# A change to a kernel

A Trainium2 kernel in raw Bass. Each change is traced through the code before it is run; then its result is given, and at the end why.

## The inputs

From the reference program:

~~~python
kernel_name = 'mk_prb_d1_jaxref_r4_e74d09'
~~~

The reference program's inputs, by name, type and shape:

~~~text
L0_attn_x: float32 [4, 2048, 256]
L0_attn_Wq: float32 [256, 256]
L0_attn_bq: float32 [256]
L0_attn_Wk: float32 [256, 256]
L0_attn_bk: float32 [256]
L0_attn_Wv: float32 [256, 256]
L0_attn_bv: float32 [256]
L0_attn_Wo: float32 [256, 256]
L0_attn_bo: float32 [256]
L0_ffn_k0: bool [512, 1024]
L0_ffn_k1: bool [1024, 1024]
L0_ffn_k2: bool [1024, 256]
L0_ffn_s0: float32 []
L0_ffn_s1: float32 []
L0_ffn_s2: float32 []
~~~

## The kernel

This version passes the check below. Parts that the changes do not touch are left out, as marked.

~~~python
from contextlib import ExitStack
import numpy as np
import concourse.bass as bass
from concourse import mybir
ALU = mybir.AluOpType
ACT = mybir.ActivationFunctionType
AX = mybir.AxisListType
F32 = mybir.dt.float32
F32R = mybir.dt.float32r
BF16 = mybir.dt.bfloat16
U8 = mybir.dt.uint8
I32 = mybir.dt.int32
P = 128
B, N, D, H = 4, 2048, 256, 16
DH = D // H
T = B * N
G = B * H
F = 1024
C = 512
NC = T // C
CB = N // C
TT = C // P
DT = D // P
FT = F // P
KT = N // P
PARTS = 2
AUG = 3 * DH
ROWS = AUG + PARTS
EPS = 1e-5
PART_BUFS = 4
FFN_WEIGHTS_AT = 4
COLUMNS = [CB // 2 * (r % 2) + r // 2 for r in range(CB)]
HALF = DH // 2
SCALE = 1.0 / float(np.sqrt(np.float32(D)))
SAFE = 40.0
THETA = 10000.0
HEADS = 4
PASSES = G // HEADS
STEPS = HEADS * KT
PBUF = 4
FFN_FROM = 2
PIECES = 4
SUMS = 2 * FT
FIRST, SECOND, THIRD = range(3)
GROUPS = (FT // 2, FT // 2, 1)
GROUPS_PER_PASS = sum(GROUPS)
BURSTS = (2, 1, 2, 2, 1) * 2
ROUNDS = [(KT * j + sum(BURSTS[:n]), BURSTS[n]) for j in range(HEADS) for n in range(len(BURSTS))]
PROJECT_AT = (3 * len(BURSTS) + 1, 3 * len(BURSTS) + 4)
VISITS_PER_ROUND = ((4, 2, 2), (3, 3, 2), (6, 5, 5))
K_LAST = FT - 2
def stage_parts(layer):
    if layer < THIRD:
        return [(0, k, low) for k in range((DT, FT)[layer]) for low in range(2)]
    return [(t, k, low) for ks in (range(K_LAST), range(K_LAST, FT)) for t in range(TT // 2) for k in ks for low in range(2)]
def visits():
    out = []
    for layer in (FIRST, SECOND, THIRD):
        parts = [(layer, group, stage, *part) for group in range(GROUPS[layer]) for stage in range(2) for part in stage_parts(layer)]
        while parts:
            for count in VISITS_PER_ROUND[layer]:
                out.append(parts[:count])
                parts = parts[count:]
    return out
def first_of(layer, stage, part):
    return part == stage_parts(layer)[0]
def last_of(layer, stage, part):
    return part == stage_parts(layer)[-1]
def rounds():
    left, out, ends = visits(), [], []
    for at, (first, count) in enumerate(ROUNDS):
        n = 3 if count == 2 else 0
        out.append(left[:n])
        ends.append([(layer, group) for visit in left[:n] for layer, group, stage, *part in visit
                     if stage == 1 and last_of(layer, stage, tuple(part))])
        left = left[n:]
    assert not left
    return out, ends
VISITS, ENDS = rounds()
def number_of(i, layer, group):
    return GROUPS_PER_PASS * i + sum(GROUPS[:layer]) + group
def ahead(b, r, n):
    return (b, r + n) if r + n < CB else (b + 1, r + n - CB)
def exists(last_batch, r, n):
    return not last_batch or r + n < CB
def prepare(nc, a, w, scratch):
    ctx = ExitStack()
    with ctx:
        def sb(name, shape, dt):
            return ctx.enter_context(nc.sbuf_tensor(name, shape, dt))
        def sem(name):
            return ctx.enter_context(nc.semaphore(name))
# ... lines 93 to 95 left out
        eps = sb("eps", [P, 1], F32)
        minus_one = sb("minus_one", [P, 1], F32)
        std = sb("std", [P, 2, TT], F32)
        rstd = sb("rstd", [P, 2, TT], F32)
        shift_ln = sb("shift_ln", [P, 2, TT], F32)
        xn = sb("xn", [P, 2, TT, D], F32)
        x_hi = sb("xn_hi", [P, 2, DT, C], F32R)
        x_lo = sb("xn_lo", [P, 2, DT, C], F32R)
        cos = sb("cos", [P, N], F32)
        sin = sb("sin", [P, N], F32)
        wqk = sb("wqk", [P, 2, DT, D], F32)
        wqk_hi = sb("wqk_hi", [P, 2, DT, 2, P], F32R)
        wqk_lo = sb("wqk_lo", [P, 2, DT, 2, P], F32R)
# ... lines 109 to 120 left out
        norms = sb("norms", [P, C], F32)
        v_sb = sb("v_sb", [P, 2, H, TT, DH], F32)
        k0 = sb("k0", [P, 2 * DT, F], U8)
        k1 = sb("k1", [P, FT, F], U8)
# ... lines 125 to 140 left out
        ps_t = ctx.enter_context(nc.psum_tensor("ps_t", [P, DT, C], F32))
        ps_p = ctx.enter_context(nc.psum_tensor("ps_p", [P, 2, 2, C], F32))
        ps_n = ctx.enter_context(nc.psum_tensor("ps_n", [2 * 32, C], F32))
        ps_v = ctx.enter_context(nc.psum_tensor("ps_v", [P, TT // 2, D], F32))
# ... lines 145 to 156 left out
        w_split = sem("w_split")
        signs_ready = sem("signs_ready")
        d0_ready = sem("d0_ready")
        xn_ready = sem("xn_ready")
        xn_turned = sem("xn_turned")
        x_high = sem("x_high")
        x_split = sem("x_split")
        x_stored = [sem(f"x_stored{u}") for u in range(2)]
        proj_ready = sem("proj_ready")
        square_ready = sem("square_ready")
        products_ready = sem("products_ready")
        v_done = sem("v_done")
        v_ready = sem("v_ready")
        v_stored = [sem(f"v_stored{u}") for u in range(2)]
        norm_done = sem("norm_done")
        norm_used = sem("norm_used")
# ... lines 173 to 182 left out
        zero_ready = sem("zero_ready")
        fill_ready = sem("fill_ready")
        fill_stored = sem("fill_stored")
        x_c = a["x"].rearrange("b (r t p) d -> (b r) p t d", p=P, t=TT)
        q_out = scratch["q"].rearrange("(a m) (b p) (r n) -> b m r p a n", m=2, p=P, n=C)
        k_out = scratch["k"].rearrange("(a m) (b p) (r n) -> b m r p a n", m=2, p=P, n=C)
        hi_out = scratch["xn_hi"].rearrange("c (k p) n -> c p k n", p=P)
        lo_out = scratch["xn_lo"].rearrange("c (k p) n -> c p k n", p=P)
        v_out = scratch["v"].rearrange("(b h) p (r t) d -> b r p h (t d)", b=B, r=CB)
        of_pairs = wqk[:].rearrange("p n k (m two) -> p n k m two", two=2)
        block = ctx.enter_context(nc.Block())
        def here(c):
            return slice((c % CB) * C, (c % CB + 1) * C)
        @block.sync
        def _(sp):
# ... lines 198 to 209 left out
            sp.dma_start(k1[:], a["k1"].rearrange("(k p) n -> p k n", p=P)).then_inc(ffn_loaded, 16)
            sp.dma_start(k2[:], a["k2"].rearrange("(k p) n -> p k n", p=P)).then_inc(ffn_loaded, 16)
            sp.wait_ge(zero_ready, 1)
            sp.dma_start(scratch["shift"][1], fill[:].bitcast(F32)).then_inc(fill_stored, 16)
            def store_x(c):
                u = c % 2
                sp.wait_ge(x_split, c + 1)
                sp.dma_start(hi_out[c], x_hi[:, u].bitcast(F32)).then_inc(x_stored[u], 16)
                sp.dma_start(lo_out[c], x_lo[:, u].bitcast(F32)).then_inc(x_stored[u], 16)
            def store_parts(n):
                b, r, j = n // (4 * CB), n // 4 % CB, n % 4
                u = n % PART_BUFS
                sp.wait_ge(parts_ready, n + 1)
                to = q_out[b, j, COLUMNS[r]] if j < 2 else k_out[b, j % 2, r]
                sp.dma_start(to, parts[:, u].bitcast(F32)).then_inc(parts_stored[u], 16)
            store_x(0)
            for c in range(NC):
                if c > 0:
                    store_parts(4 * c - 2)
                    store_parts(4 * c - 1)
                if c + 1 < NC:
                    store_x(c + 1)
                store_parts(4 * c)
                store_parts(4 * c + 1)
                sp.wait_ge(v_ready, 2 * c + 2)
                sp.dma_start(v_out[c // CB, c % CB], v_sb[:, c % 2].rearrange("p h t d -> p h (t d)")).then_inc(v_stored[c % 2], 16)
            store_parts(4 * NC - 2)
            store_parts(4 * NC - 1)
            sp.wait_ge(fill_ready, 2)
            sp.dma_start(scratch["shift"][0], fill[:].bitcast(F32)).then_inc(fill_stored, 16)
            sp.wait_ge(fill_stored, 32)
            for u in range(2):
                sp.wait_ge(x_stored[u], 32 * (NC // 2))
                sp.wait_ge(v_stored[u], 16 * (NC // 2))
            for u in range(PART_BUFS):
                sp.wait_ge(parts_stored[u], 16 * (4 * NC // PART_BUFS))
        @block.scalar
        def _(act):
            def load_x(c):
                act.dma_start(x_chunk[:, c % 2], x_c[c]).then_inc(chunk_loaded[c % 2], 16)
            def deviation(c):
                u = c % 2
                act.wait_ge(var_ready, c + 1)
                nc.scalar.activation(std[:, u], moments[:, u, :, 1], ACT.Sqrt, bias=eps[:, 0:1]).then_inc(std_ready, 1)
            def normalise(c):
                u = c % 2
                act.wait_ge(ln_ready, c + 1)
                if c >= 2:
                    act.wait_ge(xn_turned, c - 1)
                for t in range(TT):
                    last = nc.scalar.activation(xn[:, u, t], x_chunk[:, u, t], ACT.Identity,
                                                bias=shift_ln[:, u, t:t + 1], scale=rstd[:, u, t:t + 1])
                last.then_inc(xn_ready, 1)
                if c + 2 < NC:
                    act.wait_ge(xn_ready, c + 1)
                    load_x(c + 2)
            def high(c):
                u = c % 2
                act.wait_ge(xn_turned, c + 1)
                if c >= 2:
                    act.wait_ge(x_stored[u], 32 * (c // 2))
                nc.scalar.activation(x_hi[:, u].rearrange("p k n -> p (k n)"), ps_t[:].rearrange("p k n -> p (k n)"),
                                     ACT.Copy).then_inc(x_high, 1)
            def part(n):
                c, j, u = n // 4, n % 4, n % PART_BUFS
                act.wait_ge(turn_done, n + 1)
                if j == 0 and c >= 2:
                    act.wait_ge(norm_done, c - 1)
                nc.scalar.activation(square[:, c % 2, j], turned[:, n % 3], ACT.Square).then_inc(square_ready, 1)
                if n >= PART_BUFS:
                    act.wait_ge(parts_stored[u], 16 * (n // PART_BUFS))
                nc.scalar.activation(parts[:, u, 0], turned[:, n % 3], ACT.Copy).then_inc(part_high, 1)
            def values(c, half):
                u = c % 2
                act.wait_ge(v_done, 2 * c + half + 1)
                if c >= 2 and half == 0:
                    act.wait_ge(v_stored[u], 16 * (c // 2))
                t = slice(half * TT // 2, (half + 1) * TT // 2)
                nc.scalar.activation(v_sb[:, u, :, t].rearrange("p h t d -> p t h d"), ps_v[:].rearrange("p t (h d) -> p t h d", d=DH),
                                     ACT.Copy).then_inc(v_ready, 1)
            def ffn_weights(r):
                if r == 0:
                    act.wait_ge(d0_ready, 1)
                    act.wait_ge(signs_ready, 1)
                    act.wait_ge(ffn_loaded, 16 * 6)
                if r < DT:
                    nc.scalar.activation(w["w0"][:, r], d0[:, r], ACT.Copy, scale=sign[:, 0:1])
                nc.scalar.activation(w["w1"][:, r], k1[:, r], ACT.Identity, bias=sign_n[:, 1:2], scale=sign2[:, 1:2])
                nc.scalar.activation(w["w2"][:, r], k2[:, r], ACT.Identity, bias=minus_one[:, 0:1], scale=2.0)
            load_x(0)
            load_x(1)
            deviation(0)
            normalise(0)
            high(0)
            deviation(1)
            normalise(1)
            deviation(2)
            act.wait_ge(weights_loaded, 16 * 6)
            for c in range(NC):
                if c > 0:
                    part(4 * c - 2)
                    part(4 * c - 1)
                if c + 1 < NC:
                    high(c + 1)
                values(c, 0)
                part(4 * c)
                if c + 2 < NC:
                    normalise(c + 2)
                part(4 * c + 1)
                if c + 3 < NC:
                    deviation(c + 3)
                if FFN_WEIGHTS_AT <= c < FFN_WEIGHTS_AT + FT:
                    ffn_weights(c - FFN_WEIGHTS_AT)
                values(c, 1)
            part(4 * NC - 2)
            part(4 * NC - 1)
            act.wait_ge(bound2_ready, 1)
            nc.scalar.activation(bound[:], bound2[:], ACT.Sqrt).then_inc(bound_ready, 1)
        @block.tensor
        def _(pe):
            def turn(c):
                u = c % 2
                pe.wait_ge(xn_ready, c + 1)
                if c > 0:
                    pe.wait_ge(x_split, c)
                for t in range(TT):
                    for k in range(DT):
                        last = nc.tensor.transpose(ps_t[:, k, t * P:(t + 1) * P], xn[:, u, t, k * P:(k + 1) * P], ident[:])
                last.then_inc(xn_turned, 1)
            def project(n):
                c, of = n // 2, n % 2
                u = c % 2
                if n == 0:
                    pe.wait_ge(w_split, 1)
                if of == 0:
                    pe.wait_ge(x_split, c + 1)
                if n >= 2:
                    pe.wait_ge(products_ready, 2 * n - 2)
                for m in range(2):
                    for k in range(DT):
                        w_hi, w_lo = wqk_hi[:, of, k, m], wqk_lo[:, of, k, m]
                        to = ps_p[:, n % 2, m]
                        nc.tensor.matmul(to, w_hi, x_hi[:, u, k], start=(k == 0), stop=False)
                        nc.tensor.matmul(to, w_hi, x_lo[:, u, k], start=False, stop=False)
                        last = nc.tensor.matmul(to, w_lo, x_hi[:, u, k], start=False, stop=(k == DT - 1))
                last.then_inc(proj_ready, 1)
            def values(c, half):
                u = c % 2
                if 2 * c + half > 0:
                    pe.wait_ge(v_ready, 2 * c + half)
                for n in range(TT // 2):
                    t = half * TT // 2 + n
                    at = slice(t * P, (t + 1) * P)
                    for k in range(DT):
                        nc.tensor.matmul(ps_v[:, n], x_hi[:, u, k, at], wv_hi[:, k], start=(k == 0), stop=False)
                        nc.tensor.matmul(ps_v[:, n], x_hi[:, u, k, at], wv_lo[:, k], start=False, stop=False)
                        last = nc.tensor.matmul(ps_v[:, n], x_lo[:, u, k, at], wv_hi[:, k], start=False, stop=(k == DT - 1))
                last.then_inc(v_done, 1)
            def lengths(c):
                pe.wait_ge(square_ready, 4 * c + 4)
                if c == 0:
                    pe.wait_ge(consts_ready, 1)
                else:
                    pe.wait_ge(norm_used, c)
                for j in range(4):
                    rows = slice(32 * (j // 2), 32 * (j // 2 + 1))
                    last = nc.tensor.matmul(ps_n[rows], per_head[:], square[:, c % 2, j], start=(j % 2 == 0), stop=(j % 2 == 1))
                last.then_inc(norm_done, 1)
# ... lines 378 to 389 left out
            pe.wait_ge(worst_ready, 1)
            nc.tensor.transpose(ps_t[0:1, 0, 0:P], worst[:], ident[:]).then_inc(worst_turned, 1)
            pe.wait_ge(bound_ready, 1)
            nc.tensor.matmul(ps_t[0:G, 1, 0:1], ones[:], bound[:], start=True, stop=True).then_inc(bound_spread, 1)
        @block.gpsimd
        def _(pool):
            pool.wait_ge(weights_loaded, 16 * 6)
            pool.wait_ge(w_high, 1)
            for m in range(2):
                for n in range(2):
                    nc.gpsimd.tensor_tensor(wqk_lo[:, n, :, m], of_pairs[:, n, :, :, m], wqk_hi[:, n, :, m].bitcast(F32), ALU.subtract)
            nc.gpsimd.tensor_tensor(wv_lo[:], wv[:], wv_hi[:].bitcast(F32), ALU.subtract).then_inc(w_split, 1)
            def low(n):
                pool.wait_ge(part_high, n + 1)
                p = parts[:, n % PART_BUFS]
                nc.gpsimd.tensor_tensor(p[:, 1], turned[:, n % 3], p[:, 0].bitcast(F32), ALU.subtract).then_inc(parts_ready, 1)
            for n in range(4 * NC):
                u = n % 2
                pool.wait_ge(products_ready, n + 1)
                if n >= 3:
                    pool.wait_ge(parts_ready, n - 2)
                nc.gpsimd.tensor_tensor(turned[:, n % 3], by_cos[:, u], by_sin[:, u], ALU.add if n % 2 else ALU.subtract).then_inc(turn_done, 1)
                if n > 0:
                    low(n - 1)
            low(4 * NC - 1)
        @block.vector
        def _(dve):
            steps = [0]
            def done(ins, on=None):
                steps[0] += 1
                ins.then_inc(bound_step, 1)
                dve.wait_ge(bound_step, steps[0])
            def sums(c):
                u = c % 2
                dve.wait_ge(chunk_loaded[u], 16 * (c // 2 + 1))
                for t in range(TT):
                    last = nc.vector.bn_stats(stats[:, u, t], x_chunk[:, u, t])
                last.then_inc(stat_done, 1)
                dve.wait_ge(stat_done, c + 1)
                for t in range(TT):
                    last = nc.vector.bn_aggr(moments[:, u, t], stats[:, u, t])
                last.then_inc(var_ready, 1)
            def factors(c):
                u = c % 2
                dve.wait_ge(std_ready, c + 1)
                nc.vector.reciprocal(rstd[:, u], std[:, u]).then_inc(rstd_done, 1)
                dve.wait_ge(rstd_done, c + 1)
                nc.vector.scalar_tensor_tensor(out=shift_ln[:, u], in0=moments[:, u, :, 0], scalar=-1.0, in1=rstd[:, u],
                                               op0=ALU.mult, op1=ALU.mult).then_inc(ln_ready, 1)
            def products(n):
                c, pair, out, u = n // 4, n // 2, n % 2, n % 2
                if out == 0:
                    dve.wait_ge(proj_ready, pair + 1)
                if n >= 2:
                    dve.wait_ge(turn_done, n - 1)
                of = pair % 2
                nc.vector.scalar_tensor_tensor(out=by_cos[:, u], in0=ps_p[:, of, out], scalar=bqk[:, of, out:out + 1], in1=cos[:, here(c)],
                                               op0=ALU.add, op1=ALU.mult)
                nc.vector.scalar_tensor_tensor(out=by_sin[:, u], in0=ps_p[:, of, 1 - out], scalar=bqk[:, of, 1 - out:2 - out], in1=sin[:, here(c)],
                                               op0=ALU.add, op1=ALU.mult).then_inc(products_ready, 1)
            def low(c):
                u = c % 2
                dve.wait_ge(x_high, c + 1)
                nc.vector.tensor_tensor(x_lo[:, u].rearrange("p k n -> p (k n)"), ps_t[:].rearrange("p k n -> p (k n)"),
                                        x_hi[:, u].rearrange("p k n -> p (k n)").bitcast(F32), ALU.subtract).then_inc(x_split, 1)
            def keep_norms(c):
                dve.wait_ge(norm_done, c + 1)
                if c > 0:
                    dve.wait_ge(norm_used, c)
                nc.vector.tensor_tensor(norms[0:2 * 32], norms[0:2 * 32], ps_n[:], ALU.max).then_inc(norm_used, 1)
            def bound_scores():
                dve.wait_ge(norm_used, NC)
                nc.vector.tensor_reduce(worst[:], norms[:], AX.X, ALU.max).then_inc(worst_ready, 1)
                dve.wait_ge(worst_turned, 1)
                done(nc.vector.tensor_copy(worst_row[:], ps_t[0:1, 0, 0:P]))
                done(nc.vector.tensor_tensor(prod[:], worst_row[:, 0:32], worst_row[:, 32:2 * 32], ALU.mult))
                nc.vector.tensor_reduce(bound2[:], prod[:], AX.X, ALU.max).then_inc(bound2_ready, 1)
                dve.wait_ge(bound2_ready, 1)
                nc.vector.tensor_scalar(w["loose"][:], bound2[:], (SAFE / SCALE) ** 2, 0.0, ALU.is_le, ALU.is_equal).then_inc(fill_ready, 1)
            def spread_bound():
                dve.wait_ge(bound_spread, 1)
                done(nc.vector.tensor_scalar(bcol[:], ps_t[0:G, 1, 0:1], -1.0, None, ALU.mult))
                dve.wait_ge(fill_stored, 16)
                nc.vector.tensor_scalar(fill[:], fill[:].bitcast(F32), bcol[:, 0:1], None, ALU.add).then_inc(fill_ready, 1)
# ... lines 474 to 492 left out
            for c in range(NC):
# ... lines 494 to 505 left out
                if c == 1:
                    dve.wait_ge(ffn_loaded, 16 * 6)
                    nc.vector.tensor_tensor(d0[:], k0[:, 0:DT], k0[:, DT:2 * DT], ALU.subtract).then_inc(d0_ready, 1)
                    done(nc.vector.tensor_scalar(sign2[:], s_in[:], 0.0, 2.0, ALU.is_ge, ALU.mult))
                    done(nc.vector.tensor_scalar(sign[:], sign2[:], -1.0, None, ALU.add))
# ... lines 511 to 518 left out
def maxima(nc, w, scratch):
    ctx = ExitStack()
    with ctx:
        def sb(name, shape, dt):
            return ctx.enter_context(nc.sbuf_tensor(name, shape, dt))
        def sem(name):
            return ctx.enter_context(nc.semaphore(name))
# ... lines 526 to 529 left out
        ps = ctx.enter_context(nc.psum_tensor("ps_max", [P, 2, N], F32))
# ... lines 531 to 539 left out
        def _(sp):
            loose = sp.value_load(w["loose"][0:1, 0:1], min_val=0, max_val=1)
            with sp.If(loose > 0):
                with sp.Fori(0, G) as g:
                    sp.wait_ge(scores_ready, KT * g + KT)
                    k_head, q_head = heads_of(scratch)
                    sp.dma_start(k_rows[0:2 * DH, :].bitcast(F32), k_head[g]).then_inc(rows_loaded, 16)
                    sp.dma_start(k_rows[2 * DH:AUG, :].bitcast(F32), k_head[g, 0:2]).then_inc(rows_loaded, 16)
                    sp.dma_start(q_rows[0:DH, :].bitcast(F32), q_head[g, 0:2]).then_inc(rows_loaded, 16)
                    sp.dma_start(q_rows[DH:2 * DH, :].bitcast(F32), q_head[g, 0:2]).then_inc(rows_loaded, 16)
                    sp.dma_start(q_rows[2 * DH:AUG, :].bitcast(F32), q_head[g, 2:4]).then_inc(rows_loaded, 16)
                    sp.wait_ge(shift_ready, g + 1)
                    for n in range(PARTS):
# ... lines 553 to 555 left out
        def _(pe):
            loose = pe.value_load(w["loose"][0:1, 0:1], min_val=0, max_val=1)
            with pe.If(loose > 0):
                pe.sem_inc(scores_ready, KT)
                with pe.Fori(0, G) as g:
                    pe.wait_ge(rows_loaded, 16 * 5 * g + 16 * 5)
                    for t in range(KT):
                        pe.wait_ge(scores_used, KT * g + (t + 1))
                        for c in range(CB):
                            last = nc.tensor.matmul(ps[:, t % 2, c * C:(c + 1) * C], q_rows[:, t * P:(t + 1) * P],
                                                    k_rows[:, c * C:(c + 1) * C], start=True, stop=True)
                        last.then_inc(scores_ready, 1)
                pe.wait_ge(scores_used, KT * G + 2)
        @block.vector
        def _(dve):
            loose = dve.value_load(w["loose"][0:1, 0:1], min_val=0, max_val=1)
            with dve.If(loose > 0):
                dve.sem_inc(scores_used, 2)
                dve.sem_inc(shift_stored, 16 * PARTS)
                with dve.Fori(0, G) as g:
                    for t in range(KT):
                        dve.wait_ge(scores_ready, KT * g + (KT + t + 1))
                        nc.vector.tensor_reduce(least[:, t:t + 1], ps[:, t % 2], AX.X, ALU.max, negate=True).then_inc(scores_used, 1)
                    dve.wait_ge(scores_used, KT * g + (KT + 2))
                    dve.wait_ge(shift_stored, 16 * PARTS * g + 16 * PARTS)
                    nc.vector.tensor_copy(parts[:, 0], least[:]).then_inc(split_step, 1)
                    dve.wait_ge(split_step, g + 1)
                    nc.vector.tensor_tensor(parts[:, 1], least[:], parts[:, 0].bitcast(F32), ALU.subtract).then_inc(shift_ready, 1)
GROUP_ROWS = P // 2
LOADS = 2 * (2 + 4)
def heads_of(scratch):
    return (scratch[name].rearrange("am (g e) n -> g am e n", e=HALF) for name in ("k", "q"))
def load_rows(sp, scratch, g, q_rows, k_rows, loaded):
    k_head, q_head = heads_of(scratch)
    shift = scratch["shift"].rearrange("a g (w n) -> g w a n", w=2)
    q_flat = q_rows.rearrange("p h n -> p (h n)")
    for w in range(2):
        at = GROUP_ROWS * w
        here = slice(w * N // 2, (w + 1) * N // 2)
        sp.dma_start(k_rows[at:at + 2 * DH, :].bitcast(F32), k_head[g]).then_inc(loaded, 16)
        sp.dma_start(k_rows[at + 2 * DH:at + AUG, :].bitcast(F32), k_head[g, 0:2]).then_inc(loaded, 16)
        sp.dma_start(q_flat[at:at + DH].bitcast(F32), q_head[g, 0:2, :, here]).then_inc(loaded, 16)
        sp.dma_start(q_flat[at + DH:at + 2 * DH].bitcast(F32), q_head[g, 0:2, :, here]).then_inc(loaded, 16)
        sp.dma_start(q_flat[at + 2 * DH:at + AUG].bitcast(F32), q_head[g, 2:4, :, here]).then_inc(loaded, 16)
        sp.dma_start(q_flat[at + AUG:at + ROWS].bitcast(F32), shift[g, w]).then_inc(loaded, 16)
def attend(nc, a, w, scratch, out):
    ctx = ExitStack()
    with ctx:
        def sb(name, shape, dt):
            return ctx.enter_context(nc.sbuf_tensor(name, shape, dt))
        def sem(name):
            return ctx.enter_context(nc.semaphore(name))
        k_rows = sb("k_rows", [P, 2, N], F32R)
        q_rows = sb("q_rows", [P, 2, CB // 2, C], F32R)
        v_ones = sb("v_ones", [P, 2, KT, 2 * DH], F32)
# ... lines 611 to 614 left out
        xT_hi = sb("xT_hi", [P, DT, C], F32R)
        xT_lo = sb("xT_lo", [P, DT, C], F32R)
        h1_hi = sb("h1_hi", [P, FT, C], F32R)
        h1_lo = sb("h1_lo", [P, FT, C], F32R)
# ... lines 619 to 629 left out
        ps_s = ctx.enter_context(nc.psum_tensor("ps_s", [P, 2, 2, C], F32))
        ps_o = ctx.enter_context(nc.psum_tensor("ps_o", [P, C], F32))
        ps_f = ctx.enter_context(nc.psum_tensor("ps_f", [P, 2, C], F32))
        ps_y = ctx.enter_context(nc.psum_tensor("ps_y", [P, TT // 2, D], F32))
        rows_loaded = [sem(f"rows_loaded{u}") for u in range(2)]
        v_loaded = [sem(f"v_loaded{u}") for u in range(2)]
        consts_loaded = sem("out_consts_loaded")
        xT_loaded = sem("xT_loaded")
        x_loaded = sem("x_loaded")
        y_loaded = sem("y_loaded")
        last_loaded = [sem(f"last_loaded{r}") for r in range(CB)]
        bv_spread = sem("bv_spread")
        bias_made = sem("bias_made")
        bias_ready = sem("bias_ready")
        rows_set = sem("rows_set")
# ... lines 645 to 661 left out
        group_used = sem("group_used")
        rest_ready = sem("rest_ready")
        rest_stored = sem("rest_stored")
        y_stored = sem("y_stored")
        last_done = sem("last_done")
        last_ready = sem("last_ready")
        v_src = scratch["v"]
        out_rows = scratch["heads"].rearrange("(g d) n -> g d n", d=DH)
        hi_src, lo_src = (scratch[name].rearrange("c (k p) n -> c p k n", p=P) for name in ("xn_hi", "xn_lo"))
        x_src = a["x"].rearrange("b (r t p) d -> b r p t d", p=P, t=TT)
        rest_out = scratch["rest"].rearrange("(b r t p) d -> b r p t d", b=B, p=P, t=TT)
        heads_src = scratch["heads"].rearrange("(b k p) (r n) -> b r p k n", b=B, p=P, n=C)
        y_out = out.rearrange("b (r t p) d -> b r p t d", p=P, t=TT)
        block = ctx.enter_context(nc.Block())
        @block.sync
        def _(sp):
            def load_head(g, u):
                load_rows(sp, scratch, g, q_rows[:, u], k_rows[:, u], rows_loaded[u])
            def load_v(g, u):
                sp.dma_start(v_ones[:, u, :, 0:DH], v_src[g]).then_inc(v_loaded[u], 16)
            def load_x(i):
                sp.dma_start(xT_hi[:].bitcast(F32), hi_src[i]).then_inc(xT_loaded, 16)
                sp.dma_start(xT_lo[:].bitcast(F32), lo_src[i]).then_inc(xT_loaded, 16)
            def store_head(i, j):
                u = j % 2
                sp.wait_ge(heads_ready, HEADS * i + (j + 1))
                for c in range(CB):
                    sp.dma_start(out_rows[HEADS * i + j, :, c * C:(c + 1) * C], heads[32 * c:32 * c + DH, u]).then_inc(heads_stored[u], 16)
            def one_pass(b, r, last):
                i = CB * b + r
# ... lines 692 to 703 left out
                for j in range(HEADS):
                    u = j % 2
                    if not last or j < 2:
                        sp.wait_ge(scores_ready, 2 * STEPS * i + 2 * KT * (j + 1))
                        load_head(HEADS * i + (j + 2), u)
                        sp.wait_ge(pv_done, STEPS * i + (KT * (j + 1) + PBUF))
                        sp.sem_inc(turn_begun, 1)
                        load_v(HEADS * i + (j + 2), u)
# ... lines 712 to 747 left out
            for r in range(CB):
                sp.wait_ge(last_ready, TT * (r + 1))
                sp.dma_start(y_out[B - 1, r], last_y[:, r]).then_inc(y_stored, 16)
            sp.wait_ge(y_stored, 16 * (NC + 1))
        @block.scalar
        def _(act):
            def exponentials(i, s):
                for half in range(2):
                    act.wait_ge(scores_ready, 2 * STEPS * i + (2 * s + half + 1))
                    if half == 0:
                        act.wait_ge(pv_done, STEPS * i + (s + 1))
                    nc.scalar.activation(probs[:, s % PBUF, half * 2 * C:(half + 1) * 2 * C],
                                         ps_s[:, half].rearrange("p c n -> p (c n)"), ACT.Exp, scale=SCALE).then_inc(probs_ready, 1)
            for i in range(PASSES):
                for s in range(STEPS):
                    exponentials(i, s)
        @block.tensor
        def _(pe):
            def scores(i, s, half):
                j, t = s // KT, s % KT
                u = j % 2
                if t == 0 and half == 0:
                    pe.wait_ge(rows_loaded[u], 16 * LOADS * 2 * i + 16 * LOADS * (j // 2 + 1))
                pe.wait_ge(probs_ready, 2 * STEPS * i + (2 * s + half + 1))
                for w in range(2):
                    rows = slice(GROUP_ROWS * w, GROUP_ROWS * w + ROWS)
                    last = nc.tensor.matmul(ps_s[:, half, w], k_rows[rows, u, t * P:(t + 1) * P],
                                            q_rows[rows, u, half], start=True, stop=True)
                last.then_inc(scores_ready, 1)
            def weigh(i, s):
                j, t = s // KT, s % KT
                u = j % 2
                if t == 0 and s == 0:
                    pe.wait_ge(ones_set, 1)
                if t == 0:
                    pe.wait_ge(v_loaded[u], 32 * i + 16 * (j // 2 + 1))
                    pe.wait_ge(raw_ready, HEADS * i + (j + 2))
                pe.wait_ge(probs_ready, 2 * STEPS * i + (2 * s + 4))
                for c in range(CB):
                    last = nc.tensor.matmul(ps_o[32 * c:32 * c + 2 * DH], v_ones[:, u, t], probs[:, s % PBUF, c * C:(c + 1) * C],
                                            start=(t == 0), stop=(t == KT - 1))
                last.then_inc(pv_done, 1)
            def beside(i, layer, group, stage, t, k, low):
                number = number_of(i, layer, group)
                first, final = first_of(layer, stage, (t, k, low)), last_of(layer, stage, (t, k, low))
                if first and stage == 1:
                    pe.wait_ge(stage_done, number + 1)
                if first and stage == 0:
                    if layer == FIRST and group == 0:
                        pe.wait_ge(xT_loaded, 32 * (i + 1))
                    if number > 0:
                        pe.wait_ge(group_used, 2 * number - 1)
                if layer > FIRST and group == 0 and stage == 0 and t == 0 and low == 0:
                    if k == 0:
                        pe.wait_ge(part_ready, SUMS * i + FT * layer - 2)
                    elif k == K_LAST:
                        pe.wait_ge(part_ready, SUMS * i + FT * layer)
                for half in range(2):
                    if half == 1 and first and stage == 0 and number > 0:
                        pe.wait_ge(group_used, 2 * number)
                    rows = slice(GROUP_ROWS * half, GROUP_ROWS * (half + 1))
# ... lines 809 to 812 left out
                    else:
                        out = 2 * group + bank
                        to, on = ps_f[:, bank], slice(out * P, (out + 1) * P)
                        lhs = (w0, w1)[layer][rows, k, on]
                        rhs = ((xT_hi, xT_lo), (h1_hi, h1_lo))[layer][low][rows, k]
                    last = nc.tensor.matmul(to, lhs, rhs, start=first and stage == 0, stop=final and stage == 1)
                if final:
                    last.then_inc(stage_done if stage == 0 else group_done, 1)
            def project(i, half):
                number = 2 * (i - CB) + half
                pe.wait_ge(y_loaded, 32 * i - 32 * (CB - 1))
                if number == 0:
                    pe.wait_ge(bias_ready, 1)
                else:
                    pe.wait_ge(projected_used, number)
                for n in range(TT // 2):
                    t = TT // 2 * half + n
                    for k in range(DT):
                        last = nc.tensor.matmul(ps_y[:, n], headsT[:, k, t * P:(t + 1) * P], wo[:, k], start=(k == 0), stop=(k == DT - 1))
                last.then_inc(projected, 1)
# ... lines 833 to 871 left out
        def _(pool):
            nc.gpsimd.memset(v_ones[:, :, :, DH:2 * DH], 1.0).then_inc(ones_set, 1)
            pool.sem_inc(probs_ready, 2)
            pool.wait_ge(bias_ready, 1)
            def one_pass(i):
                for j in range(HEADS):
                    u = j % 2
                    if j == 0:
                        pool.wait_ge(x_loaded, 16 * i + 16)
                        for t in range(TT):
                            add = nc.gpsimd.tensor_tensor(rest[:, t], rest[:, t], bo[:], ALU.add)
                        add.then_inc(rest_ready, 1)
                    pool.wait_ge(sums_inverted, PIECES * HEADS * i + PIECES * (j + 1))
                    nc.gpsimd.tensor_tensor(heads[:, u], heads[:, u], sums[:, u], ALU.mult).then_inc(heads_ready, 1)
# ... lines 886 to 888 left out
        def _(dve):
            def finish(i, j):
                u = j % 2
                dve.wait_ge(heads_stored[u], 32 * CB * i + 16 * CB * (j // 2 + 1))
                dve.wait_ge(pv_done, STEPS * i + (KT * (j + 1) + PBUF))
                nc.vector.tensor_copy(heads[:, u], ps_o[:]).then_inc(raw_ready, 1)
                dve.wait_ge(raw_ready, HEADS * i + (j + 3))
                dve.sem_inc(tail_begun, 1)
                nc.vector.stream_shuffle(sums[:, u], heads[:, u], [DH] * 32).then_inc(sums_spread, 1)
            def invert(i, j, piece):
                at = sums[:, j % 2, piece * (C // PIECES):(piece + 1) * (C // PIECES)]
                dve.wait_ge(sums_spread, HEADS * i + (j + 1))
                nc.vector.reciprocal(at, at).then_inc(sums_inverted, 1)
            def take(i, layer, group):
                number = number_of(i, layer, group)
                done = SUMS * i + FT * layer + 2 * group
                dve.wait_ge(group_done, number + 1)
                if layer == THIRD:
                    dve.wait_ge(rest_ready, i + 1)
                    for bank in range(2):
                        to = rest[:, TT // 2 * bank:TT // 2 * (bank + 1)].rearrange("p t d -> p (t d)")
                        nc.vector.scalar_tensor_tensor(out=to, in0=ps_f[:, bank], scalar=w["scale"][:, 0:1], in1=to,
                                                       op0=ALU.mult, op1=ALU.add).then_inc(group_used, 1)
                    return
                if done > 0:
                    dve.wait_ge(part_ready, done)
                for bank in range(2):
                    nc.vector.tensor_copy(raw[:, bank], ps_f[:, bank]).then_inc(group_used, 1)
            def split(i, layer, group, bank):
                n = 2 * group + bank
                done = SUMS * i + FT * layer + n
                hi, lo = ((h1_hi, h1_lo), (h2_hi, h2_lo))[layer]
                hi, lo = hi[:, n], lo[:, n]
                dve.wait_ge(group_used, 2 * number_of(i, layer, group) + bank + 1)
                nc.vector.tensor_scalar(hi, raw[:, bank], 0.0, None, ALU.max).then_inc(high_ready, 1)
                dve.wait_ge(high_ready, done + 1)
                nc.vector.scalar_tensor_tensor(out=lo, in0=raw[:, bank], scalar=0.0, in1=hi.bitcast(F32),
                                               op0=ALU.max, op1=ALU.subtract).then_inc(part_ready, 1)
            def take_projected(i, half):
                dve.wait_ge(y_loaded, 32 * i - 32 * (CB - 1))
                dve.wait_ge(projected, 2 * (i - CB) + half + 1)
                pair = y[:, TT // 2 * half:TT // 2 * (half + 1)].rearrange("p t d -> p (t d)")
                nc.vector.tensor_tensor(pair, ps_y[:].rearrange("p t d -> p (t d)"), pair, ALU.add).then_inc(projected_used, 1)
            def one_pass(i, projects, last=False):
                for n, (first, count) in enumerate(ROUNDS):
                    j, ended = first // KT, first + count
                    for layer, group in ENDS[n]:
                        take(i, layer, group)
                    if ended % KT == 0:
                        finish(i, j)
                    for layer, group in ENDS[n]:
                        if layer < THIRD:
                            split(i, layer, group, 0)
                            split(i, layer, group, 1)
                    if projects and n in PROJECT_AT:
                        take_projected(i, PROJECT_AT.index(n))
                    piece = n % (len(ROUNDS) // HEADS)
                    if HEADS * i + j > 0 and piece < PIECES:
                        invert(*((i, j - 1) if j > 0 else (i - 1, HEADS - 1)), piece)
            nc.vector.memset(k_rows[:].bitcast(F32), 1.0).then_inc(rows_set, 1)
            dve.sem_inc(raw_ready, 2)
            dve.wait_ge(consts_loaded, 48)
            for k in range(DT):
                last = nc.vector.tensor_copy(bv_wide[:, k], bv[:, k:k + 1].broadcast_to([P, P]))
            last.then_inc(bv_spread, 1)
            dve.wait_ge(bias_made, 1)
            nc.vector.tensor_tensor(bo[:], bo[:], ps_y[:, 0], ALU.add).then_inc(bias_ready, 1)
            for i in range(PASSES):
                one_pass(i, i >= CB, last=i == PASSES - 1)
            for piece in range(PIECES):
                invert(PASSES - 1, HEADS - 1, piece)
            for r in range(CB):
# ... lines 961 to 964 left out
def layer(nc, a, out):
    def dram(name, shape, dt):
        return nc.dram_tensor(name, shape, dt, kind="Internal").ap()
    scratch = {
        "q": dram("q_parts", [2 * PARTS, G * HALF, N], F32),
        "k": dram("k_parts", [2 * PARTS, G * HALF, N], F32),
        "v": dram("v_heads", [G, P, KT, DH], F32),
        "xn_hi": dram("xn_hi_d", [NC, D, C], F32),
        "xn_lo": dram("xn_lo_d", [NC, D, C], F32),
        "shift": dram("row_shift", [PARTS, G, N], F32),
        "heads": dram("heads_t", [G * DH, N], F32),
        "rest": dram("rest_sum_d", [T, D], F32),
    }
    with ExitStack() as ctx:
        w = {
            "w0": ctx.enter_context(nc.sbuf_tensor("ffn_w0", [P, DT, F], F32R)),
            "w1": ctx.enter_context(nc.sbuf_tensor("ffn_w1", [P, FT, F], F32R)),
            "w2": ctx.enter_context(nc.sbuf_tensor("ffn_w2", [P, FT, D], F32R)),
            "scale": ctx.enter_context(nc.sbuf_tensor("ffn_scale", [P, 1], F32)),
            "loose": ctx.enter_context(nc.sbuf_tensor("loose", [1, 1], I32)),
        }
        prepare(nc, a, w, scratch)
        maxima(nc, w, scratch)
        attend(nc, a, w, scratch, out)
def tables():
    inv = np.float32(1.0) / np.float32(THETA) ** (np.arange(0, DH, 2, dtype=np.float32) / np.float32(DH))
    angle = np.arange(N, dtype=np.float32)[None, :] * inv.astype(np.float32)[:, None]
    half = P // H
    cos, sin = (np.tile(of(angle), (P // half, 1)).astype(np.float32) for of in (np.cos, np.sin))
    same = (np.arange(P)[:, None] // half == np.arange(32)[None, :] // (32 // H)).astype(np.float32)
    return {"cos": cos, "sin": sin, "ident": np.eye(P, dtype=np.float32), "per_head": same}
INPUTS = {"x": "L0_attn_x", "Wq": "L0_attn_Wq", "bq": "L0_attn_bq", "Wk": "L0_attn_Wk", "bk": "L0_attn_bk", "Wv": "L0_attn_Wv",
          "bv": "L0_attn_bv", "Wo": "L0_attn_Wo", "bo": "L0_attn_bo", "k0": "L0_ffn_k0", "k1": "L0_ffn_k1", "k2": "L0_ffn_k2",
          "s0": "L0_ffn_s0", "s1": "L0_ffn_s1", "s2": "L0_ffn_s2"}
def kernel(**inputs):
# ... lines 1000 to 1010 left out
    for name, x in arrays.items():
        args[name[3:]] = nc.dram_tensor(name, x.shape, mybir.dt.from_np(x.dtype), kind="ExternalInput").ap()
    out = nc.dram_tensor("out_y", (B, N, D), F32, kind="ExternalOutput").ap()
# ... lines 1014 to 1017 left out
~~~

## The check

Each version is built for the chip and then run in the instruction-level simulator with its race detector on. The run must end, and the outputs must be finite and agree with the reference within bounds. A version can fail by a data race, a semaphore race, a deadlock, NaN or inf, wrong values, a read of memory that it has not written, or a refusal by the build. The simulator fills memory that was never written with NaN and refuses most reads of bytes that still belong to an earlier tile. The race detector takes semaphore waits and drains, with what follows from them, as order. Queue order serves between TensorE's matmuls and transposes, except in the row-tile case below; on another engine it does not order a compute instruction's write after an earlier compute instruction's read, whatever the distance. It also counts as data races, when nothing orders them, two engines on one PSUM bank and 32-partition quadrant, reads included; two matmuls from different row tiles of one tiling mode into one bank and quadrant; and two Pool instructions in which different Q7 cores both read or both write the same 16 partitions, the cores being counted from each operand's start partition. A wait on an engine's compute instruction covers its earlier compute instructions. Most reads of SBUF or PSUM bytes last written under another tensor's name are refused, padding included.

## Change 1, to the kernel above

~~~diff
--- before.py
+++ after.py
@@ -47,6 +47,7 @@
 BURSTS = (2, 1, 2, 2, 1) * 2
 ROUNDS = [(KT * j + sum(BURSTS[:n]), BURSTS[n]) for j in range(HEADS) for n in range(len(BURSTS))]
 PROJECT_AT = (3 * len(BURSTS) + 1, 3 * len(BURSTS) + 4)
+SPLIT_AT = 2 * len(BURSTS) + 4
 VISITS_PER_ROUND = ((4, 2, 2), (3, 3, 2), (6, 5, 5))
 K_LAST = FT - 2
 def stage_parts(layer):
@@ -99,6 +100,7 @@
         rstd = sb("rstd", [P, 2, TT], F32)
         shift_ln = sb("shift_ln", [P, 2, TT], F32)
         xn = sb("xn", [P, 2, TT, D], F32)
+        x_t = sb("xn_t", [P, 2, DT, C], F32)
         x_hi = sb("xn_hi", [P, 2, DT, C], F32R)
         x_lo = sb("xn_lo", [P, 2, DT, C], F32R)
         cos = sb("cos", [P, N], F32)
@@ -160,6 +162,7 @@
         xn_ready = sem("xn_ready")
         xn_turned = sem("xn_turned")
         x_high = sem("x_high")
+        x_copied = sem("x_copied")
         x_split = sem("x_split")
         x_stored = [sem(f"x_stored{u}") for u in range(2)]
         proj_ready = sem("proj_ready")
@@ -186,9 +189,6 @@
         x_c = a["x"].rearrange("b (r t p) d -> (b r) p t d", p=P, t=TT)
         q_out = scratch["q"].rearrange("(a m) (b p) (r n) -> b m r p a n", m=2, p=P, n=C)
         k_out = scratch["k"].rearrange("(a m) (b p) (r n) -> b m r p a n", m=2, p=P, n=C)
-        hi_out = scratch["xn_hi"].rearrange("c (k p) n -> c p k n", p=P)
-        lo_out = scratch["xn_lo"].rearrange("c (k p) n -> c p k n", p=P)
-        v_out = scratch["v"].rearrange("(b h) p (r t) d -> b r p h (t d)", b=B, r=CB)
         of_pairs = wqk[:].rearrange("p n k (m two) -> p n k m two", two=2)
         block = ctx.enter_context(nc.Block())
         def here(c):
@@ -213,9 +213,8 @@
             sp.dma_start(scratch["shift"][1], fill[:].bitcast(F32)).then_inc(fill_stored, 16)
             def store_x(c):
                 u = c % 2
-                sp.wait_ge(x_split, c + 1)
-                sp.dma_start(hi_out[c], x_hi[:, u].bitcast(F32)).then_inc(x_stored[u], 16)
-                sp.dma_start(lo_out[c], x_lo[:, u].bitcast(F32)).then_inc(x_stored[u], 16)
+                sp.wait_ge(x_copied, c + 1)
+                sp.dma_start(scratch["xn"][c], x_t[:, u].rearrange("p k n -> p (k n)")).then_inc(x_stored[u], 16)
             def store_parts(n):
                 b, r, j = n // (4 * CB), n // 4 % CB, n % 4
                 u = n % PART_BUFS
@@ -232,14 +231,14 @@
                 store_parts(4 * c)
                 store_parts(4 * c + 1)
                 sp.wait_ge(v_ready, 2 * c + 2)
-                sp.dma_start(v_out[c // CB, c % CB], v_sb[:, c % 2].rearrange("p h t d -> p h (t d)")).then_inc(v_stored[c % 2], 16)
+                sp.dma_start(scratch["v"][c], v_sb[:, c % 2].rearrange("p h t d -> p (h t d)")).then_inc(v_stored[c % 2], 16)
             store_parts(4 * NC - 2)
             store_parts(4 * NC - 1)
             sp.wait_ge(fill_ready, 2)
             sp.dma_start(scratch["shift"][0], fill[:].bitcast(F32)).then_inc(fill_stored, 16)
             sp.wait_ge(fill_stored, 32)
             for u in range(2):
-                sp.wait_ge(x_stored[u], 32 * (NC // 2))
+                sp.wait_ge(x_stored[u], 16 * (NC // 2))
                 sp.wait_ge(v_stored[u], 16 * (NC // 2))
             for u in range(PART_BUFS):
                 sp.wait_ge(parts_stored[u], 16 * (4 * NC // PART_BUFS))
@@ -266,10 +265,14 @@
             def high(c):
                 u = c % 2
                 act.wait_ge(xn_turned, c + 1)
-                if c >= 2:
-                    act.wait_ge(x_stored[u], 32 * (c // 2))
                 nc.scalar.activation(x_hi[:, u].rearrange("p k n -> p (k n)"), ps_t[:].rearrange("p k n -> p (k n)"),
                                      ACT.Copy).then_inc(x_high, 1)
+            def copy_x(c):
+                u = c % 2
+                if c >= 2:
+                    act.wait_ge(x_stored[u], 16 * (c // 2))
+                nc.scalar.activation(x_t[:, u].rearrange("p k n -> p (k n)"), ps_t[:].rearrange("p k n -> p (k n)"),
+                                     ACT.Copy).then_inc(x_copied, 1)
             def part(n):
                 c, j, u = n // 4, n % 4, n % PART_BUFS
                 act.wait_ge(turn_done, n + 1)
@@ -301,6 +304,7 @@
             deviation(0)
             normalise(0)
             high(0)
+            copy_x(0)
             deviation(1)
             normalise(1)
             deviation(2)
@@ -311,6 +315,7 @@
                     part(4 * c - 1)
                 if c + 1 < NC:
                     high(c + 1)
+                    copy_x(c + 1)
                 values(c, 0)
                 part(4 * c)
                 if c + 2 < NC:
@@ -332,6 +337,7 @@
                 pe.wait_ge(xn_ready, c + 1)
                 if c > 0:
                     pe.wait_ge(x_split, c)
+                    pe.wait_ge(x_copied, c)
                 for t in range(TT):
                     for k in range(DT):
                         last = nc.tensor.transpose(ps_t[:, k, t * P:(t + 1) * P], xn[:, u, t, k * P:(k + 1) * P], ident[:])
@@ -449,7 +455,7 @@
                                                op0=ALU.add, op1=ALU.mult).then_inc(products_ready, 1)
             def low(c):
                 u = c % 2
-                dve.wait_ge(x_high, c + 1)
+                dve.wait_ge(x_copied, c + 1)
                 nc.vector.tensor_tensor(x_lo[:, u].rearrange("p k n -> p (k n)"), ps_t[:].rearrange("p k n -> p (k n)"),
                                         x_hi[:, u].rearrange("p k n -> p (k n)").bitcast(F32), ALU.subtract).then_inc(x_split, 1)
             def keep_norms(c):
@@ -635,6 +641,8 @@
         v_loaded = [sem(f"v_loaded{u}") for u in range(2)]
         consts_loaded = sem("out_consts_loaded")
         xT_loaded = sem("xT_loaded")
+        xT_high = sem("xT_high")
+        xT_split = sem("xT_split")
         x_loaded = sem("x_loaded")
         y_loaded = sem("y_loaded")
         last_loaded = [sem(f"last_loaded{r}") for r in range(CB)]
@@ -665,9 +673,8 @@
         y_stored = sem("y_stored")
         last_done = sem("last_done")
         last_ready = sem("last_ready")
-        v_src = scratch["v"]
+        v_src = scratch["v"].rearrange("c p (h t d) -> c p h t d", h=H, t=TT)
         out_rows = scratch["heads"].rearrange("(g d) n -> g d n", d=DH)
-        hi_src, lo_src = (scratch[name].rearrange("c (k p) n -> c p k n", p=P) for name in ("xn_hi", "xn_lo"))
         x_src = a["x"].rearrange("b (r t p) d -> b r p t d", p=P, t=TT)
         rest_out = scratch["rest"].rearrange("(b r t p) d -> b r p t d", b=B, p=P, t=TT)
         heads_src = scratch["heads"].rearrange("(b k p) (r n) -> b r p k n", b=B, p=P, n=C)
@@ -678,10 +685,10 @@
             def load_head(g, u):
                 load_rows(sp, scratch, g, q_rows[:, u], k_rows[:, u], rows_loaded[u])
             def load_v(g, u):
-                sp.dma_start(v_ones[:, u, :, 0:DH], v_src[g]).then_inc(v_loaded[u], 16)
+                for r in range(CB):
+                    sp.dma_start(v_ones[:, u, r * TT:(r + 1) * TT, 0:DH], v_src[CB * (g // H) + r, :, g % H]).then_inc(v_loaded[u], 16)
             def load_x(i):
-                sp.dma_start(xT_hi[:].bitcast(F32), hi_src[i]).then_inc(xT_loaded, 16)
-                sp.dma_start(xT_lo[:].bitcast(F32), lo_src[i]).then_inc(xT_loaded, 16)
+                sp.dma_start(xT_lo[:].bitcast(F32).rearrange("p k n -> p (k n)"), scratch["xn"][i]).then_inc(xT_loaded, 16)
             def store_head(i, j):
                 u = j % 2
                 sp.wait_ge(heads_ready, HEADS * i + (j + 1))
@@ -780,7 +787,7 @@
                 if t == 0 and s == 0:
                     pe.wait_ge(ones_set, 1)
                 if t == 0:
-                    pe.wait_ge(v_loaded[u], 32 * i + 16 * (j // 2 + 1))
+                    pe.wait_ge(v_loaded[u], 16 * CB * 2 * i + 16 * CB * (j // 2 + 1))
                     pe.wait_ge(raw_ready, HEADS * i + (j + 2))
                 pe.wait_ge(probs_ready, 2 * STEPS * i + (2 * s + 4))
                 for c in range(CB):
@@ -794,7 +801,7 @@
                     pe.wait_ge(stage_done, number + 1)
                 if first and stage == 0:
                     if layer == FIRST and group == 0:
-                        pe.wait_ge(xT_loaded, 32 * (i + 1))
+                        pe.wait_ge(xT_split, i + 1)
                     if number > 0:
                         pe.wait_ge(group_used, 2 * number - 1)
                 if layer > FIRST and group == 0 and stage == 0 and t == 0 and low == 0:
@@ -899,6 +906,11 @@
                 at = sums[:, j % 2, piece * (C // PIECES):(piece + 1) * (C // PIECES)]
                 dve.wait_ge(sums_spread, HEADS * i + (j + 1))
                 nc.vector.reciprocal(at, at).then_inc(sums_inverted, 1)
+            def split_x(i):
+                dve.wait_ge(xT_loaded, 16 * (i + 1))
+                nc.vector.tensor_copy(xT_hi[:], xT_lo[:].bitcast(F32)).then_inc(xT_high, 1)
+                dve.wait_ge(xT_high, i + 1)
+                nc.vector.tensor_tensor(xT_lo[:], xT_lo[:].bitcast(F32), xT_hi[:].bitcast(F32), ALU.subtract).then_inc(xT_split, 1)
             def take(i, layer, group):
                 number = number_of(i, layer, group)
                 done = SUMS * i + FT * layer + 2 * group
@@ -942,6 +954,8 @@
                             split(i, layer, group, 1)
                     if projects and n in PROJECT_AT:
                         take_projected(i, PROJECT_AT.index(n))
+                    if n == SPLIT_AT and not last:
+                        split_x(i + 1)
                     piece = n % (len(ROUNDS) // HEADS)
                     if HEADS * i + j > 0 and piece < PIECES:
                         invert(*((i, j - 1) if j > 0 else (i - 1, HEADS - 1)), piece)
@@ -951,6 +965,7 @@
             for k in range(DT):
                 last = nc.vector.tensor_copy(bv_wide[:, k], bv[:, k:k + 1].broadcast_to([P, P]))
             last.then_inc(bv_spread, 1)
+            split_x(0)
             dve.wait_ge(bias_made, 1)
             nc.vector.tensor_tensor(bo[:], bo[:], ps_y[:, 0], ALU.add).then_inc(bias_ready, 1)
             for i in range(PASSES):
@@ -968,9 +983,8 @@
     scratch = {
         "q": dram("q_parts", [2 * PARTS, G * HALF, N], F32),
         "k": dram("k_parts", [2 * PARTS, G * HALF, N], F32),
-        "v": dram("v_heads", [G, P, KT, DH], F32),
-        "xn_hi": dram("xn_hi_d", [NC, D, C], F32),
-        "xn_lo": dram("xn_lo_d", [NC, D, C], F32),
+        "v": dram("v_heads", [NC, P, H * TT * DH], F32),
+        "xn": dram("xn_d", [NC, P, DT * C], F32),
         "shift": dram("row_shift", [PARTS, G, N], F32),
         "heads": dram("heads_t", [G * DH, N], F32),
         "rest": dram("rest_sum_d", [T, D], F32),
~~~

### Trace

1. The hunks, in order.
- `SPLIT_AT = 2 * len(BURSTS) + 4` = 24, a DVE round index.
- `x_t` [P, 2, 2, 512] F32 in `prepare`; semaphore `x_copied`.
- `hi_out`, `lo_out`, `v_out` removed.
- `store_x`: one DMA from `x_t`, waiting `x_copied`; the v store goes flat to `scratch["v"][c]`; the final `x_stored` wait is halved.
- `high` loses its `x_stored` wait; `copy_x` is added on ACT, called after each `high`.
- `turn` gains a wait on `x_copied`; DVE `low` waits `x_copied` in place of `x_high`.
- `attend`: `xT_high`, `xT_split`; `v_src` five-dimensional; `load_v` in four DMAs; `load_x` one DMA into `xT_lo`; the `v_loaded` target changes; `beside` waits `xT_split`; `split_x` on DVE, called at round 24 and once before the loop.
- DRAM tensors `v` and `xn` reshaped.

2. Removed wait in `high`. What now guards `x_hi[:, u]` against readers of chunk c-2? The DMA reader is gone. PE `project` and `values` and DVE `low` remain. `high(c)` runs in ACT iteration c-1. Iteration c-2 ended with `values(c-2, 1)`, which waits `v_done` 2(c-2)+2. `part(4(c-1)-1)` precedes it too, needing `turn_done`, hence `products_ready`, hence `proj_ready` for the second projection of c-2. For c=2: `v_done` 2 and `proj_ready` 2, so all PE reads of slot 0 are over. DVE: `turn(c)` waits `x_split` c, covering `low(c-1)` and `low(c-2)`, and `high(c)` waits `xn_turned` c+1. All three readers are ordered.

3. `x_lo[:, u]` loses its DMA reader as well. `low(c)` waits `x_copied` c+1, signalled by ACT after the waits of step 2, so the PE reads of `x_lo` for c-2 are behind it.

4. `ps_t` banks: `high(c)` and `copy_x(c)` are both ACT reads. Could DVE `low(c)` read the same bank meanwhile? It waits `x_copied` c+1, which is the later ACT instruction and covers `high(c)`, so the RAW on `x_hi` is covered too. PE `turn(c+1)` waits `x_split` c+1 and `x_copied` c+1. The Trainium skill's PSUM page counts read against read on one bank and quadrant as a collision; here the chain is ACT, then DVE, then PE, with no overlap.

5. `x_t` reuse: `copy_x(c)` waits `x_stored[u]` at 16*(c//2). c=2: 16, the store of chunk 0. c=8: 64, the stores of 0, 2, 4, 6. c=15: 112, the seven stores of 1 to 13. The next store needs `x_copied` c+1, so no other increment meets the wait. The final target is 16*8 = 128 per slot, with NC=16 giving eight stores each.

6. Can ACT and SP lock? `copy_x(c+1)` needs the store of c-1. SP issues `store_x(c-1)` in its iteration c-2, after `store_parts(4(c-2)-1)`, which needs `part` of that number, issued by ACT at the start of its own iteration c-2. ACT is in iteration c, past that. `store_x` now waits an earlier signal than before. No cycle.

7. Space in `prepare`: `x_t` costs 2*2*512*4 = 8192 bytes a partition. Visible big ones: the weights 48 KiB, `xn`, `x_hi`, `x_lo`, `cos`, `sin`, `v_sb` 8 each, the three `wqk` tensors 12, `k0` and `k1` 12, `norms` 2. The declarations of `parts`, `square`, `turned`, `fill`, `d0` and others are left out, so the total cannot be formed. It may be tight; the risk remains.

8. v layout: `v_sb[:, c % 2]` is [128, 16, 4, 16], flattened to 1024, matching `[NC, P, H * TT * DH]`. Load: `v_src[CB * (g // H) + r, :, g % H]` is [128, 4, 16] into `v_ones[:, u, 4r:4r+4, 0:16]`. g=17, r=2 takes chunk 6, head 1, tiles 8 to 11. Token r*512+t*128+p is the same key order as the old `(r t)`. Indices agree.

9. `v_loaded`: each load adds 4*16 = 64, two per slot per pass, so 128i + 64(j//2+1). i=0, j=0: 64; j=2: 128; i=15, j=3: 1920+128 = 2048. A load into a slot is issued only after `pv_done` of the head before, so all four DMAs must have landed to reach a target; increments of a later load cannot fill it. Full counts only, as the DMA page of the Trainium skill requires.

10. `load_x` and `split_x`. The DMA writes `xT_lo` through a F32 view, 1024 values, same name. `split_x(i)` waits `xT_loaded` 16(i+1): one DMA per pass, exact. `tensor_copy` to F32R `xT_hi`, wait on `xT_high` i+1, then the in-place subtract on identical patterns. The RAW on `xT_hi` and the WAR on `xT_lo` are closed by that wait. PE waits `xT_split` i+1, and the subtract's signal covers the copy. Both outputs are written as F32R by DVE, legal for the matmul. Numerically it is the same hi and remainder.

11. Is `xT_hi`, now written by DVE, safe against PE reads of pass i? The FIRST layer has 32 parts at 8 per two-step round, so four such rounds: n = 0, 2, 3, 5. The call of `load_x(i+1)` is left out. It already had to overwrite both tensors after those reads, and its guard is not edited. `split_x(i+1)` follows it by `xT_loaded`, so the order carries over.

12. Deadlock: does DVE at round 24 wait for a load which SP issues only after later DVE work? Round 24 is in head 2, after `finish(i, 1)` at round 19 and after the inversion of head 1 in rounds 20 to 23. So SP work of iteration j=1, even a store of head 1, needs nothing after round 23. A load placed in iteration j=3 would lock, as `weigh` of head 3 needs `finish(i, 2)`. The placement is in the unprinted part of `one_pass`; no printed line shows the lock. `split_x(0)` comes after `bv_spread` and the `rows_set` memset, so PE and SP can proceed with the bias and the loads.

13. End: `not last` skips a split for a sixteenth index beyond NC, so the total is 16 splits. `x_high` keeps its increment with no printed waiter, which is harmless.

14. Weighing: every printed access closes. The riskiest new access is the DVE write of `xT_hi`, closed by `dve.wait_ge(xT_loaded, 16 * (i + 1))` behind the guard of the load. Residual risks are the unseen place of `load_x` (a hang) and the space of `prepare` (a refusal). The forecast is a pass.

Verdict before the run: it passes the check (chance of passing: 79 in 100).

### Result

The version passed the check. It also gave the right result on a Trainium2 chip.

## Why change 1 passed

A near version failed with a data race:

~~~text
PsumBankConflict: PSUM bank conflict (core 0): DVE READ(ps_t) and the earlier Activation READ(ps_t) both use PSUM bank 0, partitions 0-31, and nothing orders them: the earlier instruction is Activation instruction #10 and engine DVE is only synchronized with Activation instructions through #9.
Prior Instruction I-287 : ACT Activation out=[dt.float32@xn_t_set:[[2048, 128], [1, 1024]]] in=[dt.float32@ps_t_set:[[1024, 128], [1, 1024]], 0, 1, 0] func=ActivationFunctionType.Copy  update:S[x_copied]++1
[cut]
~~~

From that version to this one:

~~~diff
--- before.py
+++ after.py
@@ -456,5 +456,5 @@
             def low(c):
                 u = c % 2
-                dve.wait_ge(x_high, c + 1)
+                dve.wait_ge(x_copied, c + 1)
                 nc.vector.tensor_tensor(x_lo[:, u].rearrange("p k n -> p (k n)"), ps_t[:].rearrange("p k n -> p (k n)"),
                                         x_hi[:, u].rearrange("p k n -> p (k n)").bitcast(F32), ALU.subtract).then_inc(x_split, 1)
~~~

`copy_x` adds a second ACT read of `ps_t` right after the one in `high`, and DVE `low` reads the same banks to form `x_lo`. The easiest place to break is between that second read and `low`. The line that holds it is `dve.wait_ge(x_copied, c + 1)`: `copy_x` is the later of the two ACT instructions, so its count orders both reads, and also the write of `x_hi`, before `low`.

The near version waited `x_high` there. Its message names DVE READ(ps_t) against an Activation READ(ps_t) on bank 0, partitions 0-31. The Activation is I-287, writing `xn_t` and updating `x_copied`, and DVE is synchronised only through #9 while that read is #10. The deciding rule, in the message and in the Trainium skill's PSUM page, is that two engines on one bank and quadrant need an order even when both only read. The skill page measures ScalarE-read against VectorE-read as `PSUM_COLLISION` on trn2; no chip run of the near version is shown.

In the kernel before the change, `x_high` sufficed because `high` was the last ACT read of `ps_t`. On the far side, `turn` waits both `x_split` and `x_copied` before PE overwrites the banks.

The trace in hindsight. Step 4 decided it: it asked whether `low` could read the bank during the ACT reads and closed that with the wait on `x_copied`, exactly the line the near version lacks. The chunk-8 target 64, the chunk-15 target 112, the final 128 per slot and the last `v_loaded` target 2048 all recount, as do the 8192 bytes of `x_t`. Step 7 could not total the space, and steps 11 and 12 rested on the left-out call of `load_x`. The pass settles that the build finds room and that no hang arises from the placement of that load against round 24.

To carry over. When a second read of a PSUM tensor is added on one engine, check that another engine's read of the same bank and quadrant is ordered against the new instruction too, for example by a wait on it or on a later compute instruction of its engine; a wait that covers only the earlier read does not order the two.
